# A change to a kernel

A Trainium2 kernel in raw Bass for eight cores. Each change is traced through the code before it is run; then its result is given, and at the end why.

## The inputs

From the reference program:

~~~python
kernel_name = 'mk_adaln_d1_jaxref_r8_8dbf39'
~~~

The reference program's inputs, by name, type and shape, before any split over the cores:

~~~text
L0_attn_x: float32 [8, 512, 128]
L0_attn_in_proj_w: float32 [256, 128]
L0_attn_in_proj_b: float32 [256]
L0_attn_conv_w: float32 [128, 1, 4]
L0_attn_conv_b: float32 [128]
L0_attn_A_log: float32 [128, 32]
L0_attn_B_w: float32 [32, 128]
L0_attn_B_b: float32 [32]
L0_attn_C_w: float32 [32, 128]
L0_attn_C_b: float32 [32]
L0_attn_dt_w: float32 [128, 128]
L0_attn_dt_b: float32 [128]
L0_attn_out_w: float32 [128, 128]
L0_attn_out_b: float32 [128]
L0_attn_ln_g: float32 [128]
L0_attn_ln_beta: float32 [128]
L0_ffn_Wg: float32 [128, 16]
L0_ffn_W1: float32 [16, 128, 256]
L0_ffn_b1: float32 [16, 256]
L0_ffn_W11: float32 [16, 128, 256]
L0_ffn_b11: float32 [16, 256]
L0_ffn_W2: float32 [16, 256, 128]
L0_ffn_b2: float32 [16, 128]
L0_ffn_Ws1: float32 [128, 512]
L0_ffn_bs1: float32 [512]
L0_ffn_Ws11: float32 [128, 512]
L0_ffn_bs11: float32 [512]
L0_ffn_Ws2: float32 [512, 128]
L0_ffn_bs2: float32 [128]
L0_c: float32 [8, 128]
L0_wmod: float32 [128, 768]
~~~

## The kernel

This version passes the check below. Parts that the changes do not touch are left out, as marked.

~~~python
from contextlib import ExitStack
import numpy as np
import concourse.bass as bass
from concourse import mybir
F32 = mybir.dt.float32
F32R = mybir.dt.float32r
ALU = mybir.AluOpType
ACT = mybir.ActivationFunctionType
AX = mybir.AxisListType
CORES = 8
T, D, N = 512, 128, 32
E, H, HS = 16, 256, 512
P = 128
TT = T // P
NB = 2
TB = T // NB
BT = TB // P
CHUNK = 64
KC = TB // CHUNK
DL = P // N
TILES = D // DL
G = 4
UNITS = TILES // G
SHARED = HS // H
NE = SHARED + E
MH = H // P
WE = 2 * H + MH * D + 2 * MH
XPAD, KW = 2, 4
EPS = 1e-5
EULER = 2.718281828459045
LIMIT = 10.0
HUGE = 3e38
CONST = dict(ct=P, cols=16, ident=P, win=2 * D, wdt=D, wb=P, wc=P, alog_d=N, restart=TB, wout=D, wg=E,
             lng=D, lnb=D, order=E, ysel=2 * N - DL, sel=N, alog_t=TILES)
IN_B, CONV_W, CONV_B, B_B, C_B, DT_B, OUT_B, BS2 = 0, 2, 6, 7, 8, 9, 10, 11
SIZES = [6, 7, 7, 6, 6]
FIRST = [sum(SIZES[:i]) for i in range(len(SIZES))]
NG = len(SIZES)
GM = max(SIZES)
STEPS = NB * NG
NU = STEPS * KC
HALF = NU // NB
SEG = 2 * CHUNK + 1
BRING = CRING = 3
IRING = 2
SRING = 4
GRING = 4
WE_B1, WE_B11 = WE - 2 * MH, WE - MH
EARLY_W = 0
AHEAD = 3
DEDICATED, LOWS, LOW_FROM = 4, 2, 2
NBIAS, LOW = NE * MH, 64
KB = LOW + NBIAS
class Chain:
    def __init__(self, eng, sem):
        self.eng, self.sem, self.n = eng, sem, 0
    def __call__(self, ins):
        ins.then_inc(self.sem, 1)
        self.n += 1
    def wait(self, but=0):
        self.eng.wait_ge(self.sem, self.n - but)
def schedule():
    def share(n, k):
        return range(-(-n * k // KC), -(-n * (k + 1) // KC))
    def sums(u):
        step, k = divmod(u, KC)
        if k < 2 and (step == 0 or step % NG == 0):
            return [("ysum", (step - 1, range(SIZES[-1]), 3, 4))] if step and k == 0 else []
        of = step - 1 if k < 2 else step
        n = SIZES[of % NG]
        out = [("ysum", (of, range(n // 2) if k % 2 == 0 else range(n // 2, n), 2 - k // 2 * 2, 4 - k // 2 * 2))]
        return out + [("ysum", (of, range(n), 2, 3))] * (k == 3 and step % NG == NG - 1)
    def unit(u, beside=(), experts=None, late=(), before_d=(), last=False):
        step, k = divmod(u, KC)
# ... lines 75 to 78 left out
        else:
            if x is not None:
                out += [("hid", x)] + [("h11", x + 1)] * (x + 1 < NE)
            out += [("seed", u)]
# ... lines 83 to 86 left out
        if u > 1:
            out += [("prod", 0 if u == 2 else u - 1), ("wc", u)]
# ... lines 89 to 91 left out
        if u >= HALF:
            out += list(before_d) + [("d", u)]
# ... lines 94 to 99 left out
        if x is not None:
            out += q(x + 2) * (x + 2 < NE) + h1(x + 4) * (x + 4 < NE)
# ... lines 102 to 110 left out
        out += [("scan", u)]
# ... lines 112 to 116 left out
    def h1(x):
        return [("h1", x), ("act1", x)]
    def q(x):
        return [("q", x), ("gate", x)]
    def second_half(x):
        out = [("h11", x + 1)] * (NE + 1 < x + 1 < NB * NE) + [("hid", x)]
        if x + 2 < NB * NE:
            out += h1(x + 2)
        e = x - NE
        out += [("gate_t", 1)] * (e == 4) + [("b2", 1)] * (e == 5)
        out += [("second", x)] + [("acc", x - 1)] * (e > SHARED) + [("acc_shared", 1)] * (e == 7)
        low = DEDICATED + LOWS + e - LOW_FROM
        return out + [("lo", low)] * (DEDICATED + LOWS <= low < NE)
# ... lines 130 to 139 left out
    first = [([("seeds", 1)], [("gate_y", 0), ("mid0", 0)]),
             ([("warm", 6), ("mid1", 0)], [("mid2", 0), ("warm", 6), ("norm2", 0)]),
             ([("mid3", 0), ("logits", 0), ("h1", 0)], [("mid4", 0), ("act1", 0)]),
             ([("h11", 0), ("mid5", 0), ("gate_t", 0)], q(0) + h1(1) + [("gate_rows", 0)] + q(1) + h1(2) + h1(3))]
# ... lines 144 to 163 left out
    after = {NE + 1: [("mid5", 1)], NE + 2: [("fin", 0)], NB * NE - 1: [("rest", 1), ("last", 1)]}
# ... lines 165 to 167 left out
def build(nc, x, consts, wmod, wexp, b2, out):
    items = schedule()
    with ExitStack() as ctx:
        def sb(name, cols, dt=F32, parts=P):
            return ctx.enter_context(nc.sbuf_tensor(name, [parts, cols], dt))
        def bank(name, n=1):
            return ctx.enter_context(nc.psum_tensor(name, [P, 512 * n], F32))
        def sem(name):
            return ctx.enter_context(nc.semaphore(name))
# ... lines 177 to 182 left out
        def cst(name):
            a, z = at[name]
            return cs[:, a:z]
        def col(i, rows=slice(0, P)):
            return cs[rows, at["cols"][0] + i:at["cols"][0] + i + 1]
        wmod_sb, b2_sb = sb("wmod_sb", 6 * D), sb("b2_sb", D, F32, E)
        Wall = sb("WE", NE * WE)
        W = [Wall[:, k * WE:(k + 1) * WE] for k in range(NE)]
        bias_sb = sb("bias_sb", NE * 2 * MH)
        bcols = [sb(f"bcols{i}", KB) for i in range(2)]
        brows = [sb(f"brows{i}", P, F32R) for i in range(2)]
        bsel = sb("bsel", NBIAS, F32R)
        X, sct = sb("X", T), sb("sct", P)
        mc = sb("mc", 8)
        SA, CA, SB, CB, SAB = (mc[:, i:i + 1] for i in range(5))
# ... lines 198 to 202 left out
        XC = sb("XC", T + KW - 1)
        XS, ZG = sb("XS", T), sb("ZG", T)
        DT, C0, CC, U = sb("DT", T), sb("C0", T), sb("CC", T), sb("U", T)
        kap = sb("kap", NB * KC)
        bcb = sb("bcb", 1)
        BC = sb("BC", T, F32, 2 * N)
        absA, negA = sb("absA", N), sb("negA", N)
        R = [sb(f"R{b}", KC * N) for b in range(NB)]
        SC = sb("SC", N)
        DD = [sb(f"DD{i}", GM * SEG) for i in range(2)]
# ... lines 213 to 221 left out
        GR = sb("GR", GRING * TB)
        acc = sb("acc", TB)
        S = [sb(f"S{i}", MH * TB) for i in range(SRING)]
        HID = [sb(f"HID{i}", MH * TB) for i in range(2)]
        fy = sb("fy", TB)
        y_order = sb("y_order", P)
        h2H, h2L = sb("h2H", TB, F32R), sb("h2L", TB, F32R)
        W1H, W1L = ([sb(f"{n}{e}", 2 * H, F32R) for e in range(DEDICATED)] for n in ("W1H", "W1L"))
        with ExitStack() as ring:
            def rows_of(name, count):
                return [ring.enter_context(nc.sbuf_tensor(f"{name}{i}", [P, GM * TB], F32)) for i in range(count)]
            Bt, Ct, IV = rows_of("Bt", BRING), rows_of("Ct", CRING), rows_of("IV", IRING)
# ... lines 234 to 236 left out
        EB = [bank(f"e_{i}", 2) for i in range(2)]
        YSA = bank("y_sum")
        F0 = bank("f0")
        F12 = bank("f12", 2)
        F = [F0, F12[:, 0:512], F12[:, 512:1024]]
        HT_PS, XC_PS, Z_PS = F[0], [F[1], F[2]], YSA
        MOD_PS, MODR_PS, MODC_PS = EB[0][:, 0:512], F[0], F[0][:, 2 * D:2 * D + 2]
        DT_PS = [EB[1][:, 0:TB], YSA[:, 0:TB]]
        BC_PS = [EB[1][:, 512:512 + TB], YSA[:, TB:2 * TB]]
        B0_PS = F[1][:, 0:SIZES[0] * CHUNK]
        XC_PARTS = [slice(0, TB + 2 * KW), slice(TB + 2 * KW, T)]
        O_PS = [F[0], EB[0][:, 0:512]]
        H2_PS = [F[1], EB[1][:, 0:512]]
        LG_PS = [F[2], EB[0][:, 512:1024]]
        GT_PS = [F[1], EB[1][:, 0:512]]
        WARM_PS = F[2][:, 0:TB]
        YACC = [YSA[:, TB:2 * TB], EB[1][:, 512:512 + TB]]
        Y_PS = [EB[0][:, 0:TB], YSA[:, 0:TB]]
        def eb(u):
            return [EB[0], EB[1], F12][u % 3] if u < HALF else EB[u % 2]
        def eb_before(u):
            return u - (3 if u < HALF else 2)
        def h1_bank(x):
            return F[x % 2][:, :]
        def h11_bank(x):
            b, e = divmod(x, NE)
            return [F[2][:, :], EB[0][:, 512:1024]][e % 2 if b else 0]
        BCD = nc.dram_tensor("bc_rows", (NB * 2 * N, TB), F32).ap()
        GD = nc.dram_tensor("gate_rows", (E, TB), F32).ap()
        names = """g_first clipped c0_ready saved seed_ready shift_ready experts_set ld_x ld_ct ld_id ld_c1 ld_c2 ld_m1 ld_m2 dve_own act_own mexp_set d_set xc_set var_ready rstd_ready
# ... lines 267 to 278 left out
        bc_stored = [sem(f"bc_stored{i}") for i in range(NB)]
        def s(name):
            return sems[name]
        def blk(t, b):
            return t[:, b * TB:(b + 1) * TB]
        def tiles(ap, w=D):
            return ap.rearrange("p (j d) -> p j d", d=w)
        def where(u):
            step, k = divmod(u, KC)
            b, g = divmod(step, NG)
            return step, k, b, FIRST[g], SIZES[g]
        def inverses_before(step):
            return sum(SIZES[j % NG] for j in range(step))
        def segs(t, n):
            return t[:, 0:n * SEG].rearrange("p (n e) -> p n e", e=SEG)
        def chunk(t, n, k):
            return t[:, 0:n * TB].rearrange("p (n t) -> p n t", t=TB)[:, :, k * CHUNK:(k + 1) * CHUNK]
        def gate_tile(n):
            return GR[:, n % GRING * TB:(n % GRING + 1) * TB]
        def gate_row(eng, x):
            n = x - SHARED
            eng.wait_ge(s("sg_ready"), n - GRING + 1)
            eng.dma_start(gate_tile(n), GD[n:n + 1, :].broadcast_to([P, TB])
                         ).then_inc(g_loaded[n % GRING], 16)
        block = ctx.enter_context(nc.Block())
        @block.sync
        def _(sp):
            def consts_in(a, z, done):
                sp.dma_start(cs[:, a:z], consts[:, a:z]).then_inc(s(done), 16)
# ... lines 308 to 313 left out
            def rows(step, row0, tile):
                b, g = divmod(step, NG)
                n0, n = FIRST[g], SIZES[g]
                r0 = b * 2 * N + row0 + n0
                src = BCD[r0:r0 + n, :].rearrange("n t -> (n t)")
                return sp.dma_start(tile[:, 0:n * TB], src.unsqueeze(0).broadcast_to([P, n * TB]))
            def store_rows(b):
                sp.wait_ge(s("bc_ready"), b + 1)
                sp.dma_start(BCD[b * 2 * N:(b + 1) * 2 * N, :], blk(BC, b)).then_inc(bc_stored[b], 16)
                sp.wait_ge(bc_stored[b], 16)
            def load_w(k):
                sp.dma_start(W[k], wexp[k]).then_inc(w_loaded[k], 16)
            for k in range(EARLY_W):
                load_w(k)
# ... lines 328 to 352 left out
        def _(pool):
            gp = nc.gpsimd
            own = Chain(pool, s("pool_own"))
            gp.memset(mexp[:, :], -0.5).then_inc(s("mexp_set"), 1)
            gp.memset(XC[:, :], 0.0).then_inc(s("xc_set"), 1)
            for t in bcols:
                gp.memset(t[:, :], 0.0).then_inc(s("bcols_ready"), 1)
            for t in DD:
                gp.memset(t[:, :], 0.0).then_inc(s("d_set"), 1)
            pool.wait_ge(s("d_set"), 2)
            for t in DD:
                gp.memset(segs(t, GM)[:, :, 0:1], HUGE).then_inc(s("d_set"), 1)
            pool.wait_ge(s("mexp_set"), 1)
            own(gp.memset(euler[:, :], EULER))
            def inv_std(n, w):
                pool.wait_ge(s("var_ready"), n + 1)
                gp.tensor_tensor(rstd[:, 0:w], ve[:, 0:w], mexp[:, 0:w], ALU.pow).then_inc(s("rstd_ready"), 1)
            inv_std(0, TT)
            pool.wait_ge(s("ld_id"), 16)
# ... lines 372 to 377 left out
            for what, i in items:
                if what == "ub" and i:
# ... lines 380 to 386 left out
                    if i == 14:
                        own.wait()
                        gp.tensor_tensor(tiles(XG[:, :]), tiles(X[:, :]), gbias[:, :].unsqueeze(1).broadcast_to([P, TT, D]),
                                         ALU.add).then_inc(s("xg_done"), 1)
                elif what == "wc":
                    step, k, b, n0, n = where(i)
                    pool.wait_ge(s("inv_done"), inverses_before(step + 1))
                    pool.wait_ge(c_loaded[step % CRING], 16 * (step // CRING + 1))
                    r = chunk(Ct[step % CRING], n, k)
                    gp.tensor_tensor(r, r, chunk(IV[step % IRING], n, k), ALU.mult).then_inc(s("wc_done"), 1)
                elif what == "seeds":
                    a, z = (0, FIRST[NG - 1]) if i == 0 else (FIRST[NG - 1], N)
                    pool.wait_ge(s("saved"), NG - 1 + i)
                    pool.wait_ge(s("r_ready"), 2)
                    gp.tensor_tensor(SC[:, a:z], SC[:, a:z], R[1][:, a:z], ALU.mult).then_inc(s("seed_ready"), 1)
                elif what == "clip":
                    pool.wait_ge(s("dtl_ready"), i + 1)
                    gp.tensor_scalar(blk(DT, i), blk(DT, i), 0.001, 0.2, ALU.max, ALU.min).then_inc(s("clipped"), 1)
                elif what == "centre":
                    m = CHUNK // 2 - 1
                    pool.wait_ge(s("c0_ready"), 1)
                    c, c0 = (blk(t, i).rearrange("p (k t) -> p k t", k=KC) for t in (CC, C0))
                    gp.tensor_tensor(c, c0, c0[:, :, m:m + 1].broadcast_to([P, KC, CHUNK]), ALU.subtract).then_inc(s("c_ready"), 1)
                    pool.wait_ge(s("c_ready"), i + 1)
                    own(gp.tensor_tensor(kap[:, i * KC:i * KC + 1], CC[:, i * TB - 1:i * TB], c0[:, 0:1, m], ALU.add))
                    own.wait()
                    gp.tensor_tensor(kap[:, i * KC + 1:(i + 1) * KC], c[:, 0:KC - 1, CHUNK - 1], c0[:, 1:KC, m], ALU.add
                                     ).then_inc(s("kap_ready"), 1)
                elif what == "u":
                    own(gp.tensor_scalar(blk(DT, i), blk(DT, i), -1.0 / LIMIT, None, ALU.mult))
                    own.wait()
                    gp.tensor_tensor(blk(U, i), blk(DT, i), blk(XS, i), ALU.mult).then_inc(s("u_ready"), 1)
                elif what == "guards":
                    pool.wait_ge(s("gab_in"), 2)
                    pool.wait_ge(s("ld_c2"), 32)
                    own(gp.tensor_scalar(sgn[:, :], gab[:, :], 0.0, 2.0, ALU.is_ge, ALU.mult))
                    own(gp.tensor_scalar(mag[:, :], mag[:, :], 0.25, None, ALU.max))
# ... lines 424 to 448 left out
                        gp.tensor_tensor(shift[:, :], shift[:, :], rstd[:, 0:BT], ALU.mult).then_inc(s("shift_ready"), 1)
# ... lines 450 to 466 left out
        def _(pe):
# ... lines 468 to 483 left out
            def steps(b):
                pe.wait_ge(s("xs_ready"), b + 1)
                if b:
                    pe.wait_ge(s("z_ready"), 1)
                cols = blk(XS, b)
                mm(BC_PS[b][0:N, :], cst("wb")[:, 0:N], cols, start=True, stop=True)
                mm(BC_PS[b][N:2 * N, :], cst("wc")[:, 0:N], cols, start=True, stop=True).then_inc(s("bc_ps"), 1)
                mm(DT_PS[b], cst("wdt"), cols, start=True, stop=True).then_inc(s("dt_ps"), 1)
# ... lines 492 to 509 left out
            def y_sum(step, states, cols, first):
                for j in states:
                    last = mm(YSA[:, cols], y_order[:, :],
                              Ct[step % CRING][:, j * TB + cols.start:j * TB + cols.stop],
                              start=first and j == 0, stop=False, skip_group_check=True)
                return last
            def first_layer(dst, x, c0):
                b, e = divmod(x, NE)
                to = [dst[:, m * TB:(m + 1) * TB] for m in range(MH)]
                if b == 0:
                    pe.wait_ge(w_loaded[e], 16)
                part = [slice(c0 + m * P, c0 + (m + 1) * P) for m in range(MH)]
                if b:
                    if e < DEDICATED:
                        pe.wait_ge(s("lo_ready"), e + 1)
                    elif e >= DEDICATED + LOWS:
                        pe.wait_ge(s("lo_ready"), e + 1 - LOWS)
                    else:
                        pe.wait_ge(s("lod_ready"), e - DEDICATED + 1)
                    for m in range(MH):
                        mm(to[m], W1H[e][:, part[m]], h2H[:, :], start=m == 0, stop=False, skip_group_check=True)
                        mm(to[m], W1L[e][:, part[m]], h2H[:, :], start=False, stop=False, skip_group_check=True)
                    if x == NE:
                        pe.wait_ge(s("h2L_ready"), 1)
                    for m in range(MH):
                        last = mm(to[m], W1H[e][:, part[m]], h2L[:, :], start=False, stop=m == MH - 1, skip_group_check=True)
                    return last
                for m in range(MH):
                    mm(to[m], brows[1 if c0 else 0][0:KB, :], bsel[0:KB, e * MH + m:e * MH + m + 1].broadcast_to([KB, TB]),
                       start=m == 0, stop=False, skip_group_check=True)
                for m in range(MH):
                    last = mm(to[m], W[e][:, part[m]], h2T[b][:, :], start=False, stop=m == MH - 1, skip_group_check=True)
                return last
            def shared_bias(b):
                pe.wait_ge(s("gT_ready"), b + 1)
                for j in range(BT):
                    last = mm(YACC[b][:, j * D:(j + 1) * D], gT[b][:, j * P:(j + 1) * P], b2_sb[:, :], start=False,
                              stop=b > 0 and j == BT - 1, skip_group_check=True)
                last.then_inc(s("b2_ps"), 1)
# ... lines 549 to 569 left out
            for what, i in items:
                if what == "ysum":
# ... lines 572 to 579 left out
                    last = y_sum(step, states, slice(k0 * CHUNK, k1 * CHUNK), new)
# ... lines 581 to 656 left out
        def _(act):
            A = nc.scalar.activation
# ... lines 659 to 675 left out
            def xs(b):
                act.wait_ge(s("conv_done"), b + 1)
                A(blk(XS, b), blk(XS, b), ACT.Silu).then_inc(s("xs_ready"), 1)
            def soft(b):
                act.wait_ge(s("dtv_ready"), b + 1)
                A(blk(DT, b), blk(DT, b), ACT.Exp).then_inc(s("dte_ready"), 1)
                act.wait_ge(s("dte_ready"), b + 1)
                A(blk(DT, b), blk(DT, b), ACT.Ln, bias=1.0).then_inc(s("dtl_ready"), 1)
            def ratios(b):
                act.wait_ge(s("kap_ready"), b + 1)
                for k in range(0 if b else 1, KC):
                    last = A(R[b][:, k * N:(k + 1) * N], (negA if b else absA)[:, :], ACT.Exp,
                             scale=kap[:, b * KC + k:b * KC + k + 1])
                last.then_inc(s("r_ready"), 1)
# ... lines 690 to 700 left out
            for what, i in items:
                if what == "exp":
# ... lines 703 to 705 left out
                    elif i > 2:
                        act.wait_ge(s("prod_done"), eb_before(i) + 1)
                    act.wait_ge(s("c_ready"), b + 1)
                    c = CC[:, b * TB + k * CHUNK:b * TB + (k + 1) * CHUNK].unsqueeze(2).broadcast_to([P, CHUNK, 2])
                    for j in range(n):
                        last = A(eb(i)[:, j * SEG + 1:(j + 1) * SEG].rearrange("p (t w) -> p t w", w=2), c, ACT.Exp,
                                 scale=absA[:, n0 + j:n0 + j + 1])
                    if b and k == 0:
                        act.wait_ge(s("seed_ready"), 1 if step < STEPS - 1 else 2)
                        last = nc.scalar.copy(segs(eb(i), n)[:, :, 0], SC[:, n0:n0 + n])
                    last.then_inc(s("exp_done"), 1)
                elif what == "ratios":
                    ratios(i)
                elif what == "inv":
                    step, j = i
                    b, g = divmod(step, NG)
                    if step >= IRING:
                        act.wait_ge(s("wc_done"), KC * (step - IRING + 1))
                    act.wait_ge(s("c_ready"), b + 1)
                    A(IV[step % IRING][:, j * TB:(j + 1) * TB], blk(CC, b), ACT.Exp,
                      scale=negA[:, FIRST[g] + j:FIRST[g] + j + 1]).then_inc(s("inv_done"), 1)
# ... lines 727 to 786 left out
        def _(dve):
            V = nc.vector
            own = Chain(dve, s("dve_own"))
            def stats(src, n, w):
                for j in range(w):
                    own(V.bn_stats(st[:, 6 * j:6 * j + 6], src[:, j * P:(j + 1) * P]))
                own.wait()
                for j in range(w):
                    own(V.bn_aggr(mv[:, 2 * j:2 * j + 2], st[:, 6 * j:6 * j + 6]))
                own.wait()
                V.tensor_scalar(ve[:, 0:w], mv[:, 1:2 * w:2], EPS, None, ALU.add).then_inc(s("var_ready"), 1)
# ... lines 798 to 814 left out
            def conv(b):
                y = blk(XS, b)
                def tap(k):
                    return XC[:, b * TB + k:b * TB + k + TB]
                own(V.tensor_scalar(y, tap(0), col(CONV_W), col(CONV_B), ALU.mult, ALU.add))
                for k in range(1, KW):
                    own.wait()
                    ins = V.scalar_tensor_tensor(out=y, in0=tap(k), scalar=col(CONV_W + k), in1=y,
                                                 op0=ALU.mult, op1=ALU.add)
                    if k < KW - 1:
                        own(ins)
                ins.then_inc(s("conv_done"), 1)
            def steps(b):
                dve.wait_ge(s("bc_ps"), b + 1)
                if b:
                    dve.wait_ge(s("dt_ps"), b + 1)
                V.tensor_scalar(blk(BC, b), BC_PS[b][0:2 * N, :], bcb[0:2 * N, :], None, ALU.add
                                ).then_inc(s("bc_ready"), 1)
                dve.wait_ge(s("dt_ps"), b + 1)
                V.tensor_scalar(blk(DT, b), DT_PS[b], col(DT_B), 0.0, ALU.add, ALU.min
                                ).then_inc(s("dtv_ready"), 1)
            def sums(b):
                dt, c, c0, m = blk(DT, b), blk(CC, b), blk(C0, b), CHUNK // 2 - 1
                dve.wait_ge(s("dtl_ready"), b + 1)
                own(V.tensor_scalar(dt, dt, 0.001, 0.2, ALU.max, ALU.min))
                own.wait()
                own(V.tensor_tensor_scan(c0, cst("restart"), dt, 0.0, ALU.mult, ALU.add))
                own.wait()
                c, c0 = (v.rearrange("p (k t) -> p k t", k=KC) for v in (c, c0))
                V.tensor_tensor(c, c0, c0[:, :, m:m + 1].broadcast_to([P, KC, CHUNK]), ALU.subtract
                                ).then_inc(s("c_ready"), 1)
                V.scalar_tensor_tensor(out=blk(U, b), in0=dt, scalar=-1.0 / LIMIT, in1=blk(XS, b),
                                       op0=ALU.mult, op1=ALU.mult).then_inc(s("u_ready"), 1)
                dve.wait_ge(s("c_ready"), b + 1)
                ka = kap[:, b * KC:(b + 1) * KC]
                V.scalar_tensor_tensor(out=ka[:, 1:KC], in0=c[:, 0:KC - 1, CHUNK - 1], scalar=-1.0,
                                       in1=c0[:, 1:KC, m], op0=ALU.mult, op1=ALU.subtract).then_inc(s("kap_ready"), 1)
            dve.wait_ge(s("xc_ready"), 1)
            conv(0)
# ... lines 854 to 857 left out
            def pairs(ap):
                return ap.rearrange("p (j k) -> p j k", j=BT)[:, :, 0:2].unsqueeze(3).broadcast_to([P, BT, 2, E])
            for what, i in items:
                if what == "ub" and i == 0:
                    dve.wait_ge(s("d_set"), 4)
                    dve.wait_ge(s("b0_ps"), 1)
                    dve.wait_ge(s("u_ready"), 1)
                    n = SIZES[0]
                    V.tensor_tensor(segs(DD[0], n)[:, :, 1:SEG:2], B0_PS.rearrange("p (n t) -> p n t", t=CHUNK),
                                    U[:, 0:CHUNK].unsqueeze(1).broadcast_to([P, n, CHUNK]), ALU.mult).then_inc(s("ub0_done"), 1)
                    dve.wait_ge(s("ub0_done"), 1)
                elif what == "seed":
                    step, k, b, n0, n = where(i)
                    dve.wait_ge(s("exp_done"), i + 1)
                    to = segs(eb(i), n)[:, :, 0]
                    if k:
                        if i == 1:
                            dve.wait_ge(s("r_ready"), 1)
                        own.wait()
                        own(V.tensor_tensor(to, segs(eb(i - 1), n)[:, :, SEG - 1],
# ... lines 878 to 880 left out
                elif what == "d":
                    step, k, b, n0, n = where(i)
                    d, e = segs(DD[i % 2], n)[:, :, 1:SEG:2], segs(eb(i), n)[:, :, 1:SEG:2]
# ... lines 884 to 886 left out
                    V.tensor_tensor(d, e, chunk(Bt[step % BRING], n, k) if i else d, ALU.mult).then_inc(s("d_done"), 1)
                elif what == "scan":
# ... lines 889 to 891 left out
                    e = eb(i)[:, 0:n * SEG]
                    own(V.tensor_tensor_scan(e, DD[i % 2][:, 0:n * SEG], e, 0.0, ALU.subtract, ALU.min))
                elif what == "save":
                    step, k, b, n0, n = where(i)
                    own.wait()
                    V.tensor_copy(SC[:, n0:n0 + n], segs(eb(i), n)[:, :, SEG - 1]).then_inc(s("saved"), 1)
                elif what == "prod":
                    step, k, b, n0, n = where(i)
                    dve.wait_ge(s("wc_done"), i + 1)
                    own.wait()
                    r = chunk(Ct[step % CRING], n, k)
                    V.tensor_tensor(r, segs(eb(i), n)[:, :, 2:SEG:2], r, ALU.mult).then_inc(s("prod_done"), 1)
                elif what == "steps":
                    steps(i)
                elif what == "sums":
                    dve.wait_ge(s("clipped"), 1)
                    V.tensor_tensor_scan(blk(C0, i), cst("restart"), blk(DT, i), 0.0, ALU.mult, ALU.add).then_inc(s("c0_ready"), 1)
                elif what == "lo" and DEDICATED <= i < DEDICATED + LOWS:
# ... lines 910 to 1042 left out
def kernel(**inputs):
    import concourse.bacc as bacc
    from concourse.bass_utils import run_bass_kernel_spmd
    arrays, shared = lay_out(inputs)
    nc = bacc.Bacc("TRN2", target_bir_lowering=False, num_devices=CORES)
    program(nc, {**arrays[0], **shared})
    r = run_bass_kernel_spmd(nc, [{**a, **shared} for a in arrays], core_ids=list(range(CORES)))
    ys = [r.results[c]["out_0"].reshape(P, TT, D).transpose(1, 0, 2).reshape(T, D) for c in range(CORES)]
    return np.stack(ys)
def program(nc, arrays):
    aps = {k: nc.dram_tensor(k, v.shape, mybir.dt.from_np(v.dtype), kind="ExternalInput").ap()
           for k, v in arrays.items()}
    out = nc.dram_tensor("out_0", (P, T), F32, kind="ExternalOutput").ap()
    build(nc, aps["in_x"], aps["in_consts"], aps["in_wmod"], aps["in_wexp"], aps["in_b2"], out)
def lay_out(inputs):
    g = {k: np.asarray(v) for k, v in inputs.items()}
    def a(name):
        return g["L0_attn_" + name]
    def f(name):
        return g["L0_ffn_" + name]
    def row(v):
        return np.broadcast_to(v[None, :], (P, v.shape[0]))
    def hidden_cols(v):
        return v.reshape(MH, P).T
    cols = np.zeros((P, CONST["cols"]), np.float32)
# ... lines 1068 to 1070 left out
    cols[:, B_B] = np.tile(a("B_b"), DL)
    cols[:, C_B] = np.tile(a("C_b"), DL)
# ... lines 1073 to 1080 left out
    restart = np.ones(TB, np.float32)
# ... lines 1082 to 1090 left out
    for c in range(CORES):
        parts = dict(
            win=np.concatenate([win[:, 0:D], win[:, D:][:, y_rows]], axis=1), wdt=a("dt_w").T, wb=np.tile(a("B_w").T, (1, DL)), wc=np.tile(a("C_w").T, (1, DL)),
            wout=a("out_w").T[y_rows], wg=f("Wg"), ident=np.eye(P, dtype=np.float32), ct=np.tile(g["L0_c"][c][:, None], (1, P)),
            alog_d=a("A_log"), alog_t=alog_t, cols=cols, lng=row(a("ln_g")), lnb=row(a("ln_beta")), ysel=ysel,
            order=row(np.arange(E, 0, -1).astype(np.float32)), restart=row(restart),
            sel=np.tile(np.eye(N, dtype=np.float32), (P // N, 1)))
# ... lines 1098 to 1102 left out
~~~

## The check

Each version is built for the chip and then run in the instruction-level simulator with its race detector on. The run must end, and the outputs must be finite and agree with the reference within bounds. A version can fail by a data race, a semaphore race, a deadlock, NaN or inf, wrong values, a read of memory that it has not written, or a refusal by the build. The simulator fills memory that was never written with NaN and refuses most reads of bytes that still belong to an earlier tile.

## Change 1, to the kernel above

~~~diff
--- before.py
+++ after.py
@@ -40,7 +40,9 @@
 STEPS = NB * NG
 NU = STEPS * KC
 HALF = NU // NB
-SEG = 2 * CHUNK + 1
+CW = CHUNK + 1
+TW = KC * CW
+SEG = [2 * CHUNK + 1, 2 * CW + 1]
 BRING = CRING = 3
 IRING = 2
 SRING = 4
@@ -59,6 +61,8 @@
         self.n += 1
     def wait(self, but=0):
         self.eng.wait_ge(self.sem, self.n - but)
+def by_act(u):
+    return u % KC > 0 and u >= HALF + KC
 def schedule():
     def share(n, k):
         return range(-(-n * k // KC), -(-n * (k + 1) // KC))
@@ -79,17 +83,21 @@
         else:
             if x is not None:
                 out += [("hid", x)] + [("h11", x + 1)] * (x + 1 < NE)
-            out += [("seed", u)]
+            if not by_act(u):
+                out += [("seed", u)]
         if u == 1:
             out += [("ub", 2), ("ub", 3)]
         elif u != 2 and u + 1 < NU:
             out += [("ub", u + 1)]
         if u > 1:
-            out += [("prod", 0 if u == 2 else u - 1), ("wc", u)]
+            out += [("prod", 0 if u == 2 else u - 1)] + [("seed", u)] * by_act(u) + [("wc", u)]
+            out += [("d_again", u - HALF + 1)] * (HALF - 1 <= u <= HALF)
         out += sums(u)
         if x is not None and not last:
             out += [("second", x)]
         if u >= HALF:
+            if x is not None and x + 2 < NE:
+                out += q(x + 2)
             out += list(before_d) + [("d", u)]
         ahead = u + (2 if u < HALF - 1 else 1)
         if ahead < NU and u != HALF - 2:
@@ -97,8 +105,6 @@
         if u == 1:
             out += [("wc", 0), ("wc", 1)]
         out += list(beside)
-        if x is not None:
-            out += q(x + 2) * (x + 2 < NE) + h1(x + 4) * (x + 4 < NE)
         if k == 0:
             out += [("load_b", step + BRING - 1)] * (BRING <= step + BRING - 1 < STEPS)
         if k == KC - 1:
@@ -108,6 +114,8 @@
             out += [("inv", (step + 1, j))
                     for j in (share(n, k) if step else range(AHEAD + (n - AHEAD) * max(k - 1, 0) // (KC - 1) * (k > 0),
                                                              AHEAD + (n - AHEAD) * k // (KC - 1)))]
+        if x is not None:
+            out += [("act1", x + 3)] * (x + 3 < NE) + [("h1", x + 4)] * (x + 4 < NE)
         out += [("scan", u)]
         if u == 2:
             out += [("prod", 1)]
@@ -140,7 +148,7 @@
     first = [([("seeds", 1)], [("gate_y", 0), ("mid0", 0)]),
              ([("warm", 6), ("mid1", 0)], [("mid2", 0), ("warm", 6), ("norm2", 0)]),
              ([("mid3", 0), ("logits", 0), ("h1", 0)], [("mid4", 0), ("act1", 0)]),
-             ([("h11", 0), ("mid5", 0), ("gate_t", 0)], q(0) + h1(1) + [("gate_rows", 0)] + q(1) + h1(2) + h1(3))]
+             ([("h11", 0), ("mid5", 0), ("gate_t", 0)], q(0) + h1(1) + [("gate_rows", 0)] + q(1) + h1(2) + h1(3)[:1])]
     x, split = 0, 0
     for u in range(HALF, NU):
         v = u - HALF
@@ -202,14 +210,14 @@
         Xn, hT, hbT = sb("Xn", T), sb("hT", T), sb("hbT", T)
         XC = sb("XC", T + KW - 1)
         XS, ZG = sb("XS", T), sb("ZG", T)
-        DT, C0, CC, U = sb("DT", T), sb("C0", T), sb("CC", T), sb("U", T)
+        DT, C0, CC, U = sb("DT", NB * TW), sb("C0", NB * TW), sb("CC", NB * TW), sb("U", T)
         kap = sb("kap", NB * KC)
         bcb = sb("bcb", 1)
-        BC = sb("BC", T, F32, 2 * N)
+        BC = sb("BC", NB * TW, F32, 2 * N)
         absA, negA = sb("absA", N), sb("negA", N)
         R = [sb(f"R{b}", KC * N) for b in range(NB)]
         SC = sb("SC", N)
-        DD = [sb(f"DD{i}", GM * SEG) for i in range(2)]
+        DD = [sb(f"DD{i}", GM * SEG[1]) for i in range(2)]
         yg = sb("yg", TB)
         om, X2n = sb("om", TB), sb("X2n", TB)
         h2T = [sb(f"h2T{b}", TB) for b in range(NB)]
@@ -220,17 +228,17 @@
         share, experts = sb("share", BT * 2), sb("experts", E)
         gT = [sb(f"gT{b}", TB, F32, E) for b in range(NB)]
         GR = sb("GR", GRING * TB)
-        acc = sb("acc", TB)
+        accfy = sb("accfy", TW + TB)
+        acc, fy, restart = accfy[:, 0:TB], accfy[:, TW:TW + TB], accfy[:, 0:TW]
         S = [sb(f"S{i}", MH * TB) for i in range(SRING)]
         HID = [sb(f"HID{i}", MH * TB) for i in range(2)]
-        fy = sb("fy", TB)
         y_order = sb("y_order", P)
         h2H, h2L = sb("h2H", TB, F32R), sb("h2L", TB, F32R)
         W1H, W1L = ([sb(f"{n}{e}", 2 * H, F32R) for e in range(DEDICATED)] for n in ("W1H", "W1L"))
         with ExitStack() as ring:
-            def rows_of(name, count):
-                return [ring.enter_context(nc.sbuf_tensor(f"{name}{i}", [P, GM * TB], F32)) for i in range(count)]
-            Bt, Ct, IV = rows_of("Bt", BRING), rows_of("Ct", CRING), rows_of("IV", IRING)
+            def rows_of(name, count, w):
+                return [ring.enter_context(nc.sbuf_tensor(f"{name}{i}", [P, GM * w], F32)) for i in range(count)]
+            Bt, Ct, IV = rows_of("Bt", BRING, TW), rows_of("Ct", CRING, TW), rows_of("IV", IRING, TB)
         for e in range(DEDICATED, NE):
             W1H.append(sb(f"W1H{e}", 2 * H, F32R))
             W1L.append(sb(f"W1L{e}", 2 * H, F32R))
@@ -261,9 +269,9 @@
         def h11_bank(x):
             b, e = divmod(x, NE)
             return [F[2][:, :], EB[0][:, 512:1024]][e % 2 if b else 0]
-        BCD = nc.dram_tensor("bc_rows", (NB * 2 * N, TB), F32).ap()
+        BCD = nc.dram_tensor("bc_rows", (NB * 2 * N, TW), F32).ap()
         GD = nc.dram_tensor("gate_rows", (E, TB), F32).ap()
-        names = """g_first clipped c0_ready saved seed_ready shift_ready experts_set ld_x ld_ct ld_id ld_c1 ld_c2 ld_m1 ld_m2 dve_own act_own mexp_set d_set xc_set var_ready rstd_ready
+        names = """restart_set ratio_in seeded g_first clipped c0_ready saved seed_ready shift_ready experts_set ld_x ld_ct ld_id ld_c1 ld_c2 ld_m1 ld_m2 dve_own act_own mexp_set d_set xc_set var_ready rstd_ready
             xn_ready xg_done sct_ready mod_ps modr_ps modc_ready hT_ps hT_ready inp_ps xc_ready z_ready
             conv_done xs_ready dt_ps bc_ps dtv_ready dte_ready dtl_ready bc_ready c_ready u_ready kap_ready r_ready
             abs_in abs_ready exp_done inv_done ub_done wc_done d_done prod_done ysum_done yg_done
@@ -281,6 +289,12 @@
             return sems[name]
         def blk(t, b):
             return t[:, b * TB:(b + 1) * TB]
+        def wide(t, b):
+            return t[:, b * TW:(b + 1) * TW].rearrange("p (k t) -> p k t", t=CW)
+        def steps_of(t, b):
+            return wide(t, b)[:, :, 0:CHUNK]
+        def chunks(ap):
+            return ap.rearrange("p (k t) -> p k t", t=CHUNK)
         def tiles(ap, w=D):
             return ap.rearrange("p (j d) -> p j d", d=w)
         def where(u):
@@ -289,10 +303,12 @@
             return step, k, b, FIRST[g], SIZES[g]
         def inverses_before(step):
             return sum(SIZES[j % NG] for j in range(step))
-        def segs(t, n):
-            return t[:, 0:n * SEG].rearrange("p (n e) -> p n e", e=SEG)
-        def chunk(t, n, k):
-            return t[:, 0:n * TB].rearrange("p (n t) -> p n t", t=TB)[:, :, k * CHUNK:(k + 1) * CHUNK]
+        def segs(t, n, b):
+            return t[:, 0:n * SEG[b]].rearrange("p (n e) -> p n e", e=SEG[b])
+        def chunk(t, n, k, w=CHUNK, cw=CW):
+            return t[:, 0:n * KC * cw].rearrange("p (n t) -> p n t", t=KC * cw)[:, :, k * cw:k * cw + w]
+        def inverse(t, n, k):
+            return chunk(t, n, k, CHUNK, CHUNK)
         def gate_tile(n):
             return GR[:, n % GRING * TB:(n % GRING + 1) * TB]
         def gate_row(eng, x):
@@ -316,10 +332,10 @@
                 n0, n = FIRST[g], SIZES[g]
                 r0 = b * 2 * N + row0 + n0
                 src = BCD[r0:r0 + n, :].rearrange("n t -> (n t)")
-                return sp.dma_start(tile[:, 0:n * TB], src.unsqueeze(0).broadcast_to([P, n * TB]))
+                return sp.dma_start(tile[:, 0:n * TW], src.unsqueeze(0).broadcast_to([P, n * TW]))
             def store_rows(b):
                 sp.wait_ge(s("bc_ready"), b + 1)
-                sp.dma_start(BCD[b * 2 * N:(b + 1) * 2 * N, :], blk(BC, b)).then_inc(bc_stored[b], 16)
+                sp.dma_start(BCD[b * 2 * N:(b + 1) * 2 * N, :], BC[:, b * TW:(b + 1) * TW]).then_inc(bc_stored[b], 16)
                 sp.wait_ge(bc_stored[b], 16)
             def load_w(k):
                 sp.dma_start(W[k], wexp[k]).then_inc(w_loaded[k], 16)
@@ -355,13 +371,18 @@
             own = Chain(pool, s("pool_own"))
             gp.memset(mexp[:, :], -0.5).then_inc(s("mexp_set"), 1)
             gp.memset(XC[:, :], 0.0).then_inc(s("xc_set"), 1)
+            own(gp.memset(restart, 1.0))
+            own.wait()
+            gp.memset(restart[:, 0:TW:CW], 0.0).then_inc(s("restart_set"), 1)
+            gp.memset(DT[:, CHUNK::CW], 0.0).then_inc(s("restart_set"), 1)
+            gp.memset(BC[:, :], 0.0).then_inc(s("restart_set"), 1)
             for t in bcols:
                 gp.memset(t[:, :], 0.0).then_inc(s("bcols_ready"), 1)
             for t in DD:
                 gp.memset(t[:, :], 0.0).then_inc(s("d_set"), 1)
             pool.wait_ge(s("d_set"), 2)
             for t in DD:
-                gp.memset(segs(t, GM)[:, :, 0:1], HUGE).then_inc(s("d_set"), 1)
+                gp.memset(segs(t, GM, 0)[:, :, 0:1], HUGE).then_inc(s("d_set"), 1)
             pool.wait_ge(s("mexp_set"), 1)
             own(gp.memset(euler[:, :], EULER))
             def inv_std(n, w):
@@ -388,12 +409,21 @@
                         own.wait()
                         gp.tensor_tensor(tiles(XG[:, :]), tiles(X[:, :]), gbias[:, :].unsqueeze(1).broadcast_to([P, TT, D]),
                                          ALU.add).then_inc(s("xg_done"), 1)
+                elif what == "d_again":
+                    pool.wait_ge(s("prod_done"), HALF - NB + i + 1)
+                    own(gp.memset(DD[i][:, :], 0.0))
+                    own.wait()
+                    gp.memset(segs(DD[i], GM, 1)[:, :, 0:1], HUGE).then_inc(s("d_set"), 1)
                 elif what == "wc":
                     step, k, b, n0, n = where(i)
                     pool.wait_ge(s("inv_done"), inverses_before(step + 1))
                     pool.wait_ge(c_loaded[step % CRING], 16 * (step // CRING + 1))
                     r = chunk(Ct[step % CRING], n, k)
-                    gp.tensor_tensor(r, r, chunk(IV[step % IRING], n, k), ALU.mult).then_inc(s("wc_done"), 1)
+                    gp.tensor_tensor(r, r, inverse(IV[step % IRING], n, k), ALU.mult).then_inc(s("wc_done"), 1)
+                    if k == 0 and by_act(i + 1):
+                        pool.wait_ge(s("r_ready"), b + 1)
+                        gp.tensor_copy(Ct[step % CRING][:, 0:n * TW].rearrange("p (n k t) -> p n k t", k=KC, t=CW)[:, :, 0:KC - 1, CHUNK],
+                                       R[b][:, :].rearrange("p (k n) -> p n k", n=N)[:, n0:n0 + n, 1:KC]).then_inc(s("ratio_in"), 1)
                 elif what == "seeds":
                     a, z = (0, FIRST[NG - 1]) if i == 0 else (FIRST[NG - 1], N)
                     pool.wait_ge(s("saved"), NG - 1 + i)
@@ -401,21 +431,21 @@
                     gp.tensor_tensor(SC[:, a:z], SC[:, a:z], R[1][:, a:z], ALU.mult).then_inc(s("seed_ready"), 1)
                 elif what == "clip":
                     pool.wait_ge(s("dtl_ready"), i + 1)
-                    gp.tensor_scalar(blk(DT, i), blk(DT, i), 0.001, 0.2, ALU.max, ALU.min).then_inc(s("clipped"), 1)
+                    gp.tensor_scalar(steps_of(DT, i), steps_of(DT, i), 0.001, 0.2, ALU.max, ALU.min).then_inc(s("clipped"), 1)
                 elif what == "centre":
                     m = CHUNK // 2 - 1
                     pool.wait_ge(s("c0_ready"), 1)
-                    c, c0 = (blk(t, i).rearrange("p (k t) -> p k t", k=KC) for t in (CC, C0))
-                    gp.tensor_tensor(c, c0, c0[:, :, m:m + 1].broadcast_to([P, KC, CHUNK]), ALU.subtract).then_inc(s("c_ready"), 1)
+                    c, c0 = wide(CC, i), wide(C0, i)
+                    gp.tensor_tensor(c, c0, c0[:, :, m:m + 1].broadcast_to([P, KC, CW]), ALU.subtract).then_inc(s("c_ready"), 1)
                     pool.wait_ge(s("c_ready"), i + 1)
-                    own(gp.tensor_tensor(kap[:, i * KC:i * KC + 1], CC[:, i * TB - 1:i * TB], c0[:, 0:1, m], ALU.add))
+                    own(gp.tensor_tensor(kap[:, i * KC:i * KC + 1], CC[:, i * TW - 1:i * TW], c0[:, 0:1, m], ALU.add))
                     own.wait()
                     gp.tensor_tensor(kap[:, i * KC + 1:(i + 1) * KC], c[:, 0:KC - 1, CHUNK - 1], c0[:, 1:KC, m], ALU.add
                                      ).then_inc(s("kap_ready"), 1)
                 elif what == "u":
-                    own(gp.tensor_scalar(blk(DT, i), blk(DT, i), -1.0 / LIMIT, None, ALU.mult))
-                    own.wait()
-                    gp.tensor_tensor(blk(U, i), blk(DT, i), blk(XS, i), ALU.mult).then_inc(s("u_ready"), 1)
+                    own(gp.tensor_scalar(steps_of(DT, i), steps_of(DT, i), -1.0 / LIMIT, None, ALU.mult))
+                    own.wait()
+                    gp.tensor_tensor(chunks(blk(U, i)), steps_of(DT, i), chunks(blk(XS, i)), ALU.mult).then_inc(s("u_ready"), 1)
                 elif what == "guards":
                     pool.wait_ge(s("gab_in"), 2)
                     pool.wait_ge(s("ld_c2"), 32)
@@ -507,10 +537,10 @@
                 last = mm(MODR_PS[:, m * D:(m + 1) * D], sct[:, :], wmod_sb[:, src * D:(src + 1) * D], start=True, stop=True)
             last.then_inc(s("modr_ps"), 1)
             pe.wait_ge(s("order_ready"), 1)
-            def y_sum(step, states, cols, first):
+            def y_sum(step, states, k0, k1, first):
                 for j in states:
-                    last = mm(YSA[:, cols], y_order[:, :],
-                              Ct[step % CRING][:, j * TB + cols.start:j * TB + cols.stop],
+                    row = Ct[step % CRING][:, j * TW:(j + 1) * TW].rearrange("p (k t) -> p k t", t=CW)
+                    last = mm(chunks(YSA[:, 0:TB])[:, k0:k1, :], y_order[:, :], row[:, k0:k1, 0:CHUNK],
                               start=first and j == 0, stop=False, skip_group_check=True)
                 return last
             def first_layer(dst, x, c0):
@@ -534,9 +564,8 @@
                     for m in range(MH):
                         last = mm(to[m], W1H[e][:, part[m]], h2L[:, :], start=False, stop=m == MH - 1, skip_group_check=True)
                     return last
-                for m in range(MH):
-                    mm(to[m], brows[1 if c0 else 0][0:KB, :], bsel[0:KB, e * MH + m:e * MH + m + 1].broadcast_to([KB, TB]),
-                       start=m == 0, stop=False, skip_group_check=True)
+                mm(dst.rearrange("p (m t) -> p m t", m=MH), brows[1 if c0 else 0][0:KB, :],
+                   bsel[0:KB, e * MH:(e + 1) * MH].unsqueeze(2).broadcast_to([KB, MH, TB]), start=True, stop=False, skip_group_check=True)
                 for m in range(MH):
                     last = mm(to[m], W[e][:, part[m]], h2T[b][:, :], start=False, stop=m == MH - 1, skip_group_check=True)
                 return last
@@ -577,7 +606,7 @@
                         pe.wait_ge(s("bc_ready"), 2)
                     elif new:
                         pe.wait_ge(s("yg_done"), 1)
-                    last = y_sum(step, states, slice(k0 * CHUNK, k1 * CHUNK), new)
+                    last = y_sum(step, states, k0, k1, new)
                     if k1 == KC and states[-1] == SIZES[step % NG] - 1:
                         last.then_inc(s("ysum_done"), 1)
                 elif what == "res":
@@ -678,9 +707,9 @@
                 A(blk(XS, b), blk(XS, b), ACT.Silu).then_inc(s("xs_ready"), 1)
             def soft(b):
                 act.wait_ge(s("dtv_ready"), b + 1)
-                A(blk(DT, b), blk(DT, b), ACT.Exp).then_inc(s("dte_ready"), 1)
+                A(steps_of(DT, b), steps_of(DT, b), ACT.Exp).then_inc(s("dte_ready"), 1)
                 act.wait_ge(s("dte_ready"), b + 1)
-                A(blk(DT, b), blk(DT, b), ACT.Ln, bias=1.0).then_inc(s("dtl_ready"), 1)
+                A(steps_of(DT, b), steps_of(DT, b), ACT.Ln, bias=1.0).then_inc(s("dtl_ready"), 1)
             def ratios(b):
                 act.wait_ge(s("kap_ready"), b + 1)
                 for k in range(0 if b else 1, KC):
@@ -706,14 +735,19 @@
                     elif i > 2:
                         act.wait_ge(s("prod_done"), eb_before(i) + 1)
                     act.wait_ge(s("c_ready"), b + 1)
-                    c = CC[:, b * TB + k * CHUNK:b * TB + (k + 1) * CHUNK].unsqueeze(2).broadcast_to([P, CHUNK, 2])
+                    w = CHUNK + b
+                    c = wide(CC, b)[:, k, 0:w].unsqueeze(2).broadcast_to([P, w, 2])
                     for j in range(n):
-                        last = A(eb(i)[:, j * SEG + 1:(j + 1) * SEG].rearrange("p (t w) -> p t w", w=2), c, ACT.Exp,
+                        last = A(eb(i)[:, j * SEG[b] + 1:(j + 1) * SEG[b]].rearrange("p (t w) -> p t w", w=2), c, ACT.Exp,
                                  scale=absA[:, n0 + j:n0 + j + 1])
                     if b and k == 0:
                         act.wait_ge(s("seed_ready"), 1 if step < STEPS - 1 else 2)
-                        last = nc.scalar.copy(segs(eb(i), n)[:, :, 0], SC[:, n0:n0 + n])
+                        last = nc.scalar.copy(segs(eb(i), n, b)[:, :, 0], SC[:, n0:n0 + n])
                     last.then_inc(s("exp_done"), 1)
+                elif what == "seed" and by_act(i):
+                    step, k, b, n0, n = where(i)
+                    act.wait_ge(s("prod_done"), i)
+                    nc.scalar.copy(segs(eb(i), n, b)[:, :, 0], chunk(Ct[step % CRING], n, k - 1, CW)[:, :, CHUNK]).then_inc(s("seeded"), 1)
                 elif what == "ratios":
                     ratios(i)
                 elif what == "inv":
@@ -722,7 +756,7 @@
                     if step >= IRING:
                         act.wait_ge(s("wc_done"), KC * (step - IRING + 1))
                     act.wait_ge(s("c_ready"), b + 1)
-                    A(IV[step % IRING][:, j * TB:(j + 1) * TB], blk(CC, b), ACT.Exp,
+                    A(chunks(IV[step % IRING][:, j * TB:(j + 1) * TB]), steps_of(CC, b), ACT.Exp,
                       scale=negA[:, FIRST[g] + j:FIRST[g] + j + 1]).then_inc(s("inv_done"), 1)
                 elif what == "soft":
                     soft(i)
@@ -828,22 +862,22 @@
                 dve.wait_ge(s("bc_ps"), b + 1)
                 if b:
                     dve.wait_ge(s("dt_ps"), b + 1)
-                V.tensor_scalar(blk(BC, b), BC_PS[b][0:2 * N, :], bcb[0:2 * N, :], None, ALU.add
+                dve.wait_ge(s("restart_set"), 3)
+                V.tensor_scalar(steps_of(BC, b), chunks(BC_PS[b][0:2 * N, :]), bcb[0:2 * N, :], None, ALU.add
                                 ).then_inc(s("bc_ready"), 1)
                 dve.wait_ge(s("dt_ps"), b + 1)
-                V.tensor_scalar(blk(DT, b), DT_PS[b], col(DT_B), 0.0, ALU.add, ALU.min
+                V.tensor_scalar(steps_of(DT, b), chunks(DT_PS[b]), col(DT_B), 0.0, ALU.add, ALU.min
                                 ).then_inc(s("dtv_ready"), 1)
             def sums(b):
-                dt, c, c0, m = blk(DT, b), blk(CC, b), blk(C0, b), CHUNK // 2 - 1
+                dt, c, c0, m = steps_of(DT, b), wide(CC, b), wide(C0, b), CHUNK // 2 - 1
                 dve.wait_ge(s("dtl_ready"), b + 1)
                 own(V.tensor_scalar(dt, dt, 0.001, 0.2, ALU.max, ALU.min))
                 own.wait()
-                own(V.tensor_tensor_scan(c0, cst("restart"), dt, 0.0, ALU.mult, ALU.add))
+                own(V.tensor_tensor_scan(C0[:, b * TW:(b + 1) * TW], restart, DT[:, b * TW:(b + 1) * TW], 0.0, ALU.mult, ALU.add))
                 own.wait()
-                c, c0 = (v.rearrange("p (k t) -> p k t", k=KC) for v in (c, c0))
-                V.tensor_tensor(c, c0, c0[:, :, m:m + 1].broadcast_to([P, KC, CHUNK]), ALU.subtract
+                V.tensor_tensor(c, c0, c0[:, :, m:m + 1].broadcast_to([P, KC, CW]), ALU.subtract
                                 ).then_inc(s("c_ready"), 1)
-                V.scalar_tensor_tensor(out=blk(U, b), in0=dt, scalar=-1.0 / LIMIT, in1=blk(XS, b),
+                V.scalar_tensor_tensor(out=chunks(blk(U, b)), in0=dt, scalar=-1.0 / LIMIT, in1=chunks(blk(XS, b)),
                                        op0=ALU.mult, op1=ALU.mult).then_inc(s("u_ready"), 1)
                 dve.wait_ge(s("c_ready"), b + 1)
                 ka = kap[:, b * KC:(b + 1) * KC]
@@ -863,49 +897,56 @@
                     dve.wait_ge(s("b0_ps"), 1)
                     dve.wait_ge(s("u_ready"), 1)
                     n = SIZES[0]
-                    V.tensor_tensor(segs(DD[0], n)[:, :, 1:SEG:2], B0_PS.rearrange("p (n t) -> p n t", t=CHUNK),
+                    V.tensor_tensor(segs(DD[0], n, 0)[:, :, 1:2 * CHUNK:2], B0_PS.rearrange("p (n t) -> p n t", t=CHUNK),
                                     U[:, 0:CHUNK].unsqueeze(1).broadcast_to([P, n, CHUNK]), ALU.mult).then_inc(s("ub0_done"), 1)
                     dve.wait_ge(s("ub0_done"), 1)
-                elif what == "seed":
+                elif what == "seed" and not by_act(i):
                     step, k, b, n0, n = where(i)
                     dve.wait_ge(s("exp_done"), i + 1)
-                    to = segs(eb(i), n)[:, :, 0]
+                    to = segs(eb(i), n, b)[:, :, 0]
                     if k:
                         if i == 1:
                             dve.wait_ge(s("r_ready"), 1)
                         own.wait()
-                        own(V.tensor_tensor(to, segs(eb(i - 1), n)[:, :, SEG - 1],
+                        own(V.tensor_tensor(to, segs(eb(i - 1), n, b)[:, :, SEG[b] - 1],
                                             R[b][:, k * N + n0:k * N + n0 + n], ALU.mult))
                     elif b == 0:
                         own(V.memset(to, 0.0))
                 elif what == "d":
                     step, k, b, n0, n = where(i)
-                    d, e = segs(DD[i % 2], n)[:, :, 1:SEG:2], segs(eb(i), n)[:, :, 1:SEG:2]
+                    d, e = segs(DD[i % 2], n, b)[:, :, 1:2 * CHUNK:2], segs(eb(i), n, b)[:, :, 1:2 * CHUNK:2]
                     dve.wait_ge(s("exp_done"), i + 1)
                     if i:
                         dve.wait_ge(s("ub_done"), i)
+                    if by_act(i):
+                        dve.wait_ge(s("seeded"), sum(by_act(v) for v in range(i + 1)))
+                    if HALF <= i < HALF + NB:
+                        dve.wait_ge(s("d_set"), 5 + i - HALF)
                     V.tensor_tensor(d, e, chunk(Bt[step % BRING], n, k) if i else d, ALU.mult).then_inc(s("d_done"), 1)
                 elif what == "scan":
                     step, k, b, n0, n = where(i)
                     own.wait()
                     dve.wait_ge(s("d_done"), i + 1)
-                    e = eb(i)[:, 0:n * SEG]
-                    own(V.tensor_tensor_scan(e, DD[i % 2][:, 0:n * SEG], e, 0.0, ALU.subtract, ALU.min))
+                    e = eb(i)[:, 0:n * SEG[b]]
+                    own(V.tensor_tensor_scan(e, DD[i % 2][:, 0:n * SEG[b]], e, 0.0, ALU.subtract, ALU.min))
                 elif what == "save":
                     step, k, b, n0, n = where(i)
                     own.wait()
-                    V.tensor_copy(SC[:, n0:n0 + n], segs(eb(i), n)[:, :, SEG - 1]).then_inc(s("saved"), 1)
+                    V.tensor_copy(SC[:, n0:n0 + n], segs(eb(i), n, b)[:, :, SEG[b] - 1]).then_inc(s("saved"), 1)
                 elif what == "prod":
                     step, k, b, n0, n = where(i)
                     dve.wait_ge(s("wc_done"), i + 1)
                     own.wait()
-                    r = chunk(Ct[step % CRING], n, k)
-                    V.tensor_tensor(r, segs(eb(i), n)[:, :, 2:SEG:2], r, ALU.mult).then_inc(s("prod_done"), 1)
+                    w = CW if i + 1 < NU and by_act(i + 1) else CHUNK
+                    if w == CW:
+                        dve.wait_ge(s("ratio_in"), sum(by_act(j * KC + 1) for j in range(step + 1)))
+                    r = chunk(Ct[step % CRING], n, k, w)
+                    V.tensor_tensor(r, segs(eb(i), n, b)[:, :, 2:2 * w + 1:2], r, ALU.mult).then_inc(s("prod_done"), 1)
                 elif what == "steps":
                     steps(i)
                 elif what == "sums":
                     dve.wait_ge(s("clipped"), 1)
-                    V.tensor_tensor_scan(blk(C0, i), cst("restart"), blk(DT, i), 0.0, ALU.mult, ALU.add).then_inc(s("c0_ready"), 1)
+                    V.tensor_tensor_scan(C0[:, i * TW:(i + 1) * TW], restart, DT[:, i * TW:(i + 1) * TW], 0.0, ALU.mult, ALU.add).then_inc(s("c0_ready"), 1)
                 elif what == "lo" and DEDICATED <= i < DEDICATED + LOWS:
                     dve.wait_ge(s("hi_ready"), i + 1)
                     V.tensor_tensor(W1L[i][:, :], W[i][:, 0:2 * H], W1H[i][:, :].bitcast(F32), ALU.subtract
~~~

### Trace

1. Hunks in order.
 - Constants: `CW`=65, `TW`=260, `SEG`=[129, 131]; `by_act(u)` is true for u%4>0 and u>=24.
 - `schedule`: `seed` goes after `prod` when `by_act`; `d_again` at u=19 and 20; `q` moves before `d`; `act1` lags `h1` by one expert.
 - Buffers: `DT`, `C0`, `CC`, `BC`, `Bt`, `Ct`, `BCD` get 65-wide chunks; `DD` becomes 7*131; `acc`, `fy`, `restart` are slices of `accfy`.
 - Semaphores: `restart_set`, `ratio_in`, `seeded`.
 - Helpers: `wide`, `steps_of`, `chunks`, `segs(t,n,b)`, `chunk`, `inverse`; `rows` and `store_rows` move 260-wide rows.
 - Pool: new memsets, `d_again`, and the ratio copy into `Ct` pads.
 - PE: 3-D `y_sum`; one bias matmul per bank.
 - ACT: 65-wide exponentials in block 1 and a seed copy.
 - DVE: `steps`, `sums`, `d`, `scan`, `prod` on the new layout.
 Left out: parts of `lay_out`, `schedule`, `second`, `unit` and several engine bodies; nothing is guessed about them.

2. Who writes the pads? `gp.memset(DT[:, CHUNK::CW], 0.0)` sets columns 64, 129, ..., 519, eight of them. `BC` is zeroed whole. `restart` becomes ones, then after `own.wait()` zeros at 0, 65, 130, 195. DVE waits `restart_set` 3, the total of the three increments, before `steps(0)` writes `BC` or `DT`, so `sums` is covered as well. `store_rows` waits `bc_ready`, which follows that wait, so the DMA reads written pads.

3. Prefix sum. At column 64, restart is 1 and dt is 0, so C0[64]=C0[63]. At 65, restart is 0 and the sum starts over. Centering over `CW` gives CC[64]=CC[63]. The block-crossing read `CC[:, i * TW - 1:i * TW]` is column 259, a pad equal to the last step, so `kap` keeps its value.

4. `restart` shares bytes 0 to 1023 of each partition with `acc`. Could `acc` be written before the second scan reads it? The scan raises `c0_ready`; Pool's `centre` waits it and raises `c_ready`; ACT's `exp` for block 1 waits `c_ready` 2. `acc` collects block 1's expert results, scheduled after the last unit. `fy` starts at column 260, clear of `restart`. The writer's own lines are left out, so this ordering rests on that chain.

5. Scan with 131 columns. Position 0 has `HUGE`, so min gives the seed. Positions 1 to 128 are the 64 pairs. Positions 129 and 130 have DD=0 and bounds equal to those at 127 and 128: two negations with the same clip, so column 130 equals column 128. 7*131=917 is within two banks' 1024 columns. `1:2*CHUNK:2` has 64 entries and leaves 129 at zero. `SEG[b]-1` as the end state is correct in both blocks.

6. The stride change leaves old values in `DD`. `d_again` 0 waits `prod_done` 19, so scan(18), the last user of DD[0] in block 0, has finished. `d_again` 1 waits 20, for scan(19). `d_set` goes from 4 to 5 and 6; d(20) waits 5 and d(21) waits 6. Within each, `own.wait()` separates the zero fill from the `HUGE` fill. Pool at u=19 waits on prod(18), listed earlier in that unit; at u=20 `wc` 20 precedes the wait for prod(19). No cycle follows.

7. Ratio path, first trip, step 6 (units 24 to 27). Pool's `wc` 24 has `by_act(25)` true and copies R[1] k=1..3 into pads 0..2: both sides [128,n,3], after waiting `c_loaded` and `r_ready` 2. prod(24) uses w=65: `2:131:2` is 65 entries against `Ct` columns 0..64, and it waits `ratio_in` 1. Column 64 becomes R times state, the former DVE seed. For step 9 the awaited count is 4, matching steps 6 to 9. prod(27) and prod(39) use w=64.

8. ACT seed(25) waits `prod_done` 25, which is prod(24), then reads pad 0 and writes column 0 of EB[1]. The bank's prior user, prod(23), finished before exp(25). d(25) waits `seeded` 1 and `exp_done`, so DVE enters the bank after the copy; `scan` follows `d_done`. Units 25, 26, 27 count 1, 2, 3, and the last, unit 39, counts 12. Units 21 to 23 still use the DVE seed. The PSUM page of the Trainium skill forbids two engines in one bank and quadrant at once; prod(u-1) works in the other pair, and seed(u) waits for it.

9. Can a reload of `Ct` overtake the ACT read? seed(27) → `seeded` → d(27) → scan → prod(27) → PE's sum. The DMA's reuse wait is not printed, but a reload that respects prod(27) or its sum also follows the ACT read.

10. ACT now blocks inside the unit on prod(u-1). That product needs scan(u-1), `wc` u-1 and the ratio, all listed earlier. exp(u+1) already needed prod(u-1). Experts: act1(3) is dropped from the preamble and issued with x=0; q(2) uses act1(2), and q(3) in the next unit uses act1(3). h1(4) takes F[0] after act1(2). The S ring gets more slack, as slot (x+3)%4 belonged to x-1. No cycle appears.

11. Bias matmul: `dst` is 512 columns, one bank; the moving view is [100, 2, 256], 512 wide. By the skill's PSUM page, `first_mm` clears bits over the bank and overwrites; the weight matmuls with start=False then add in both halves. The former pair gave the same sums.

12. Ring overlay. The old ring was 8*1792=14336 columns, exactly 14 experts of 1024. It is now 6*1820+2*1792=14504, so borders shift. If the allocator packs in order, `Ct[0]` ends near 7280, and expert 11 (7168 to 8191) now also covers a little over the last 100 columns of `Ct[0]`. Those columns are in state 6 only; step 9 has six states and stops at 1560, so their last use is step 6, before `Ct[1]`'s last at step 7. Other straddling pairs are unchanged. The hazard does not open. Growth is about 1 KiB per partition; the full total cannot be formed.

13. Remaining shapes. `y_sum` takes `[:, k0:k1, 0:CHUNK]` on both sides in equal counts and never touches pads. `inverse` keeps 64-wide IV chunks. The bc rows are 260 long in BCD and in the tiles alike. Pool's new operands are all SBUF; PSUM is touched by ACT, DVE and PE.

14. Weighing: no certain fault was found. The riskiest new access is the ACT seed copy from the `Ct` pad into a live PSUM pair; it is closed by `act.wait_ge(s("prod_done"), i)` and by DVE's wait on `seeded`. What remains is in unprinted lines: waits for `acc`, ring reuse and the expert order. The forecast is a pass.

Verdict before the run: it passes the check (chance of passing: 82 in 100).

### Result

The version passed the check. It also gave the right result on a Trainium2 chip.

## Why change 1 passed

A near version failed with a data race:

~~~text
PsumBankConflict: PSUM bank conflict (core 0): Activation WRITE(e_1) and the earlier DVE READ(e_1) both use PSUM bank 2, partitions 0-31, and nothing orders them: the earlier instruction is DVE instruction #131 and engine Activation is only synchronized with DVE instructions through #130.
Prior Instruction I-2682 : DVE TensorTensor wait:S[ub_done]>=21 out=[dt.float32@DD1_set+1:[[917, 128], [131, 6], [2, 64]]] in=[dt.float32@e_1_set+1:[[1024, 128], [131, 6], [2, 64]], dt.float32@Bt2_set+65:[[1820, 128], [260, 6], [1, 64]]] op=AluOpType.mult  update:S[d_done]++1
[cut]
~~~

From that version to this one (the hunks that bear on the fault; 15 others are left out):

~~~diff
--- before.py
+++ after.py
@@ -64,5 +63,5 @@
         self.eng.wait_ge(self.sem, self.n - but)
 def by_act(u):
-    return u % KC > 0 and u > KC and u // HALF in ACT_SEEDS
+    return u % KC > 0 and u >= HALF + KC
 def schedule():
     def share(n, k):
@@ -907,8 +915,12 @@
                 elif what == "d":
                     step, k, b, n0, n = where(i)
-                    d, e = segs(DD[i % 2], n)[:, :, 1:2 * CHUNK:2], segs(eb(i), n)[:, :, 1:2 * CHUNK:2]
+                    d, e = segs(DD[i % 2], n, b)[:, :, 1:2 * CHUNK:2], segs(eb(i), n, b)[:, :, 1:2 * CHUNK:2]
                     dve.wait_ge(s("exp_done"), i + 1)
                     if i:
                         dve.wait_ge(s("ub_done"), i)
+                    if by_act(i):
+                        dve.wait_ge(s("seeded"), sum(by_act(v) for v in range(i + 1)))
+                    if HALF <= i < HALF + NB:
+                        dve.wait_ge(s("d_set"), 5 + i - HALF)
                     V.tensor_tensor(d, e, chunk(Bt[step % BRING], n, k) if i else d, ALU.mult).then_inc(s("d_done"), 1)
                 elif what == "scan":
@@ -916,12 +928,10 @@
                     own.wait()
                     dve.wait_ge(s("d_done"), i + 1)
-                    if by_act(i):
-                        dve.wait_ge(s("seeded"), sum(by_act(v) for v in range(i + 1)))
-                    e = eb(i)[:, 0:n * SEG]
-                    own(V.tensor_tensor_scan(e, DD[i % 2][:, 0:n * SEG], e, 0.0, ALU.subtract, ALU.min))
+                    e = eb(i)[:, 0:n * SEG[b]]
+                    own(V.tensor_tensor_scan(e, DD[i % 2][:, 0:n * SEG[b]], e, 0.0, ALU.subtract, ALU.min))
                 elif what == "save":
                     step, k, b, n0, n = where(i)
                     own.wait()
-                    V.tensor_copy(SC[:, n0:n0 + n], segs(eb(i), n)[:, :, SEG - 1]).then_inc(s("saved"), 1)
+                    V.tensor_copy(SC[:, n0:n0 + n], segs(eb(i), n, b)[:, :, SEG[b] - 1]).then_inc(s("saved"), 1)
                 elif what == "prod":
                     step, k, b, n0, n = where(i)
~~~

The place most easily broken is ACT's new seed copy into column 0 of a live PSUM pair. `act.wait_ge(s("prod_done"), i)` orders it only behind prod(i-1). DVE's d(i) comes after that product and reads the same pair, `segs(eb(i), n, b)[:, :, 1:2 * CHUNK:2]`, so it needs its own order. The columns are disjoint, but the PSUM page's rule counts bank × quadrant, not address: two engines there at once collide.

The near version waited for `seeded` only in `scan`, which is too late: `d` reads the pair before it. Its message names the read: `wait:S[ub_done]>=21`, `DD1`, `e_1`, `Bt2_set+65`, which is d(21), step 5, k=1. The Activation write is likely seed(21), and #130 likely prod(20), where ACT's wait on `prod_done` 21 ends; the cut hides the second instruction.

Here `dve.wait_ge(s("seeded"), sum(by_act(v) for v in range(i + 1)))` stands before the `tensor_tensor` in `d`: d(25) waits 1, d(39) waits 12. `scan` needs `d_done`, so it follows too. `by_act` now starts at 25, so units 21 to 23 use the DVE seed; that narrowing alone would not protect unit 25. In the kernel before the change every seed after k=0 was a DVE write; ACT's k=0 copy of block 1 preceded `exp_done`, which `d` awaits.

The trace in hindsight. The forecast was right. Step 8 decided it: d(25) waits `seeded` 1, so "DVE enters the bank after the copy", and step 14 named this copy as the riskiest access, the one the near version's message hits. Steps 4 and 9 rested on left-out lines (the writer of `acc`, the DMA's reuse wait for `Ct`), step 12 on an assumed in-order allocator, and step 10 on partly unseen expert code; the passing run reports no race or deadlock there in the simulator. The space total that step 12 could not form is settled by the build succeeding. The chip gave the right result as well.

To carry over. When a write into a PSUM pair moves to another engine, find the first instruction of the old engine that touches that bank and quadrant, at any columns, and check that its wait stands before that one and not before a later one.
